# A change to a kernel

A Trainium2 kernel in raw Bass. Each change is traced through the code before it is run; then its result is given, and at the end why.

## The inputs

From the reference program:

~~~python
kernel_name = 'mk_xattn_ffn_d2_seqx_r4_5e1875'
~~~

The reference program's inputs, by name, type and shape:

~~~text
x: float32 [4, 512, 256]
ctx_1024: float32 [4, 512, 256]
L0_xattn_Wq: float32 [256, 16]
L0_xattn_bq: float32 [16]
L0_xattn_Wk: float32 [256, 16]
L0_xattn_bk: float32 [16]
L0_xattn_Wv: float32 [256, 16]
L0_xattn_bv: float32 [16]
L0_xattn_Wc: float32 [256, 256]
L0_xattn_bc: float32 [256]
L0_xattn_Wo: float32 [256, 256]
L0_xattn_bo: float32 [256]
L0_ffn_gate_w: float32 [8, 256]
L0_ffn_w_up: float32 [8, 512, 256]
L0_ffn_w_down: float32 [8, 256, 512]
L0_ffn_expert_bias: float32 [8]
L1_xattn_Wq: float32 [256, 256]
L1_xattn_bq: float32 [256]
L1_xattn_Wk: float32 [256, 256]
L1_xattn_bk: float32 [256]
L1_xattn_Wv: float32 [256, 256]
L1_xattn_bv: float32 [256]
L1_xattn_Wo: float32 [256, 256]
L1_xattn_bo: float32 [256]
L1_ffn_Wg: float32 [256, 12]
L1_ffn_Wup: float32 [12, 256, 1024]
L1_ffn_bup: float32 [12, 1024]
L1_ffn_Wdown: float32 [12, 1024, 256]
L1_ffn_bdown: float32 [12, 256]
~~~

## The kernel

This version passes the check below. Parts that the changes do not touch are left out, as marked.

~~~python
from contextlib import ExitStack
import numpy as np
import concourse.bass as bass
from concourse import mybir
F32 = mybir.dt.float32
F32R = mybir.dt.float32r
BF16 = mybir.dt.bfloat16
I32 = mybir.dt.int32
U32 = mybir.dt.uint32
ALU = mybir.AluOpType
ACT = mybir.ActivationFunctionType
AX = mybir.AxisListType
P = 128
B, S, D = 4, 512, 256
NT = B * S // P
TB = S // P
KC = D // P
NH = 16
DH = D // NH
HG = 4
SLOTW = 32
EPS = 1e-5
BT = 256
# ... lines 24 to 27 left out
C_ID, C_TRI, C_ONE, C_CAUSAL, C_HEAD, C_FOLD, C_IE, C_IB, C_SEL, C_PLACE, C_TOK, C_SPARE, C_END = np.cumsum(
    [0, P, P, P, P, 8, DH, E1, NB1, DH + 1, E1, 2 * NT, BT // P]).tolist()
ROOM = B * S + BT
R_TOK, R_EXP, R_W, RW = D, D + 1, D + 4, D + 8
def constants():
# ... lines 33 to 46 left out
    c[:, C_SPARE:C_END] = BT // P * p[:, None] + np.arange(BT // P)[None, :]
    return c
class Chain:
    def __init__(self, engine, sem):
        self.engine, self.sem, self.base, self.turn, self.per, self.n = engine, sem, 0, 0, 0, 0
    def enter(self, turn, per):
        self.base, self.turn, self.per, self.n = self.base + self.n, turn, per, 0
    def leave(self, turns):
        assert self.n == self.per, (self.n, self.per)
        self.base, self.turn, self.per, self.n = self.base + turns * self.per, 0, 0, 0
    def link(self, ins):
        self.n += 1
        ins.then_inc(self.sem, 1)
        self.engine.wait_ge(self.sem, self.turn * self.per + (self.base + self.n))
STOP = 9
RANKS, TOTALS = 128, 256
def build(nc, A, out):
    with ExitStack() as ctx:
        def sb(name, shape, dt=F32):
            return ctx.enter_context(nc.sbuf_tensor(name, shape, dt))
        def sem(name):
            return ctx.enter_context(nc.semaphore(name))
        bank = [ctx.enter_context(nc.psum_tensor(f"bank{i}", [P, 512], F32)) for i in range(8)]
        sorted_x = nc.dram_tensor("sorted_x", (E1 * ROOM + BT, RW), F32, kind="Internal").ap()
        token_y = nc.dram_tensor("token_y", (BT + K1 * B * S, D), F32, kind="Internal").ap()
        con = sb("con", [P, C_END])
        ident = con[:, C_ID:C_TRI]
        before = con[:, C_TRI:C_ONE]
# ... lines 75 to 111 left out
        slot = sb("slot", [P, TB, E1])
        work = sb("work", [P, TB, E1])
        wtop = sb("wtop", [P, K1, NT])
        wsum = sb("wsum", [P, NT])
# ... lines 116 to 127 left out
        with ExitStack() as scope:
            def ab(name, shape, dt=F32):
                return scope.enter_context(nc.sbuf_tensor(name, shape, dt))
# ... lines 131 to 137 left out
            PW = S * (TB + 1) // 2
# ... lines 139 to 149 left out
        with ExitStack() as scope:
            def mb(name, shape, dt=F32):
                return scope.enter_context(nc.sbuf_tensor(name, shape, dt))
# ... lines 153 to 157 left out
            wrow = mb("wrow", [P, BT // P, K0])
            destf = [mb(f"destf{i}", [P, BT // P]) for i in range(2)]
            desti = [mb(f"desti{i}", [P, BT // P], I32) for i in range(2)]
            ysb = [mb(f"ysb{i}", [P, 512]) for i in range(2)]
            bup = [mb(f"bup{i}", [P, H1 // P]) for i in range(2)]
# ... lines 163 to 166 left out
        with ExitStack() as scope:
            gat = scope.enter_context(nc.sbuf_tensor("gat", [P, NT, K1 * D], F32))
# ... lines 169 to 171 left out
        setup_done = sem("setup_done")
        dve_turn, sp_turn, pool_turn = sem("dve_turn"), sem("sp_turn"), sem("pool_turn")
        zeroed, gate_exp = sem("zeroed"), sem("gate_exp")
        fold_psum, fold_ready = sem("fold_psum"), sem("fold_ready")
# ... lines 176 to 193 left out
        for i in range(2):
# ... lines 195 to 197 left out
            moe.append({n: sem(f"{n}_{i}") for n in (
                "up_in", "down_in", "x_even", "x_odd", "bias_even", "bias_odd", "dbias_even", "dbias_odd",
                "x_set", "xt_psum", "x_high", "xT_ready", "up_high", "up_ready", "down_high", "down_ready",
                "up_psum", "relu_ready", "h_raw", "h_ready", "y_psum",
                "y_ready", "y_out", "y_stored")})
        block = ctx.enter_context(nc.Block())
        x_in = A["x"].rearrange("b (t p) d -> p (b t) d", p=P)
        out_v = out.rearrange("b (t p) d -> p (b t) d", p=P)
        def row(ap, n, parts=P):
            return ap.rearrange("(a n) -> a n", a=1).broadcast_to((parts, n)) if parts > 1 else ap.rearrange("(a n) -> a n", a=1)
        loads = [
            (con[:, :], A["con"]),
# ... lines 210 to 233 left out
        LAYERS = [dict(E=E0, K=K0, H=H0, NB=NB0, up=A["up0"], dn=A["dn0"]),
                  dict(E=E1, K=K1, H=H1, NB=NB1, up=A["up1"], dn=A["L1_ffn_Wdown"])]
        @block.sync
        def _(sp):
            for dst, src in loads:
                sp.dma_start(dst, src).then_inc(weights_in, 16)
            def ctx_load(b, layer):
                sp.dma_start(ctxT[:, :, :], A["ctxT"].rearrange("(c p) n -> p c n", p=P)[:, :, bass.ts(b, S)]).then_inc(ctx_in, 16)
            ctx_load(0, 0)
            sp.wait_ge(setup_done, 1)
            def zero_rows(row, s):
                sp.dma_start(sorted_x[bass.ds(row, BT), :].rearrange("(p r) d -> p r d", p=P), zeros[:, :, :]).then_inc(s, 16)
            for e in (E0, E1):
                zero_rows(e * ROOM, zeroed)
            with sp.Fori(1, B) as b:
                sp.wait_ge(v_ready, b)
                sp.sem_inc(sp_turn, 1)
                sp.wait_ge(qk_ready, 2 * b)
                sp.sem_inc(sp_turn, 1)
                ctx_load(b, 0)
            def expert_loads(i):
                L, M, R = LAYERS[i], moe[i], route[i]
                HT, NB = L["H"] // P, L["NB"]
                CH = HT // 2
                NW = KC * L["H"]
                def hold(s, value):
                    sp.wait_ge(s, value)
                    sp.sem_inc(sp_turn, 1)
                def expert(j):
                    return sp.value_load(owneri[0:1, bass.ds(j, 1)], min_val=0, max_val=L["E"] - 1)
                def load_x(j, par):
                    if not isinstance(j, int) or j >= 2:
                        hold(M["xt_psum"], j + (-1))
                    row = sp.value_load(starti[0:1, bass.ds(j, 1)], min_val=0, max_val=L["E"] * ROOM)
                    sp.dma_start(xsc[par][:, :, :], sorted_x[bass.ds(row, BT), :].rearrange("(i p) d -> p i d", p=P)).then_inc(M[("x_even", "x_odd")[par]], 16)
                def load_up(j, par):
                    first = isinstance(j, int)
                    e = expert(j)
                    if not first or j >= 1:
                        hold(M["up_ready"], 2 * j)
                    sp.dma_start(wraw[0][:, 0:NW].rearrange("p (c n) -> p c n", c=KC),
                                 L["up"][bass.ds(e, 1)].rearrange("a (c p) n -> p (a c) n", p=P)).then_inc(M["up_in"], 16)
                    if i == 1:
                        hold(M["h_raw"], j * CH if (not first or j) else CH)
                        sp.dma_start(bup[par][:, :], A["bup1T"][bass.ds(e, 1)].rearrange("a p n -> p (a n)")).then_inc(M[("bias_even", "bias_odd")[par]], 16)
                def load_down(j, par):
                    e = expert(j)
                    if not isinstance(j, int) or j >= 1:
                        hold(M["down_ready"], 2 * j)
                    sp.dma_start(wraw[1][:, 0:NW].rearrange("p (c n) -> p c n", c=HT),
                                 L["dn"][bass.ds(e, 1)].rearrange("a (c p) n -> p (a c) n", p=P)).then_inc(M["down_in"], 16)
                    return e
                def load_bias(j, par, e):
                    hold(M["y_ready"], j + 1)
                    if i == 1:
                        sp.dma_start(bdn[par][:, :], A["L1_ffn_bdown"][bass.ds(e, 1)].broadcast_to((P, D))).then_inc(M[("dbias_even", "dbias_odd")[par]], 16)
                sp.wait_ge(R["table_ready"], 1)
                for e in range(L["E"]):
                    zero_rows(sp.value_load(placei[0:1, e:e + 1], min_val=0, max_val=L["E"] * ROOM - BT), R["tails"])
                load_up(0, 0)
                e = load_down(0, 0)
                sp.wait_ge(R["scattered"], 16 * NT * L["K"])
                sp.wait_ge(R["tails"], 16 * L["E"])
                sp.wait_ge(zeroed, 32)
                load_x(0, 0)
                load_x(1, 1)
                load_bias(0, 0, e)
                load_up(1, 1)
                load_bias(1, 1, load_down(1, 1))
                load_x(2, 0)
                load_up(2, 0)
                def step(s, par, last=False):
                    if not last:
                        load_x(s + 3, 1 - par)
                    e = load_down(s + 2, par)
                    if not last:
                        load_up(s + 3, 1 - par)
                    load_bias(s + 2, par, e)
                with sp.Fori(0, (NB - 4) // 2) as t:
                    step(2 * t, 0)
                    step(2 * t + 1, 1)
                step(NB - 4, 0)
                step(NB - 3, 1, last=True)
                sp.wait_ge(M["y_out"], NB + 2)
                for b in range(B):
                    sp.dma_start(gat[:, b * TB:(b + 1) * TB, 0:L["K"] * D],
                                 token_y[BT + b * S * L["K"]:BT + (b + 1) * S * L["K"], :].rearrange(
                                     "(t p k) d -> p t (k d)", p=P, k=L["K"])).then_inc(R[f"gathered{b}"], 16)
            if STOP >= 2:
                expert_loads(0)
            if STOP >= 3:
                sp.wait_ge(route[0]["combined"], 1)
                ctx_load(0, 1)
                with sp.Fori(1, B) as b:
                    sp.wait_ge(k1_ready, 2 * b)
                    sp.sem_inc(sp_turn, 1)
                    sp.wait_ge(v1_ready, 2 * b)
                    sp.sem_inc(sp_turn, 1)
                    ctx_load(b, 1)
            if STOP >= 4:
                expert_loads(1)
        @block.tensor
        def _(pe):
            def ln_transposes(n, b, src, lo):
                pe.wait_ge(xn_ready, n + 1)
                for c in range(KC):
                    for t in range(TB):
                        last = pe.transpose(bank[lo + c][:, t * P:(t + 1) * P], src(t, c), ident)
                    last.then_inc(xt_psum, 1)
                pe.wait_ge(xnT_ready, 2 * n + 2)
            def gate(n, gw, E, bk):
                for t in range(TB):
                    for c in range(KC):
                        last = pe.matmul(bank[bk][:, t * E:(t + 1) * E], xnT[:, c, t * P:(t + 1) * P], gw[:, c, :],
                                         start=(c == 0), stop=(c == KC - 1))
                last.then_inc(logits_psum, 1)
            def ranks(i, b, bk):
                E = LAYERS[i]["E"]
                pe.wait_ge(route[i]["sel_ready"], b + 1)
                for t in range(TB):
                    at = bank[bk][:, RANKS + t * E:RANKS + (t + 1) * E]
                    for u in range(t + 1):
                        pe.matmul(at, before if u == t else ones, sel[:, u, 0:E], start=(u == 0), stop=(u == t))
                for u in range(TB):
                    last = pe.matmul(bank[bk][:, TOTALS:TOTALS + E], ones, sel[:, u, 0:E], start=(u == 0), stop=(u == TB - 1))
                last.then_inc(route[i]["rank_psum"], 1)
            pe.wait_ge(weights_in, 16 * len(loads))
            pe.wait_ge(setup_done, 1)
            for n in range(KC):
# ... lines 363 to 366 left out
            for c in range(KC):
                pe.matmul(bank[2][0:DH + 1, 0:D], wcT[:, c, :], wo0[:, c, :], start=(c == 0), stop=False)
            pe.matmul(bank[2][0:DH + 1, 0:D], con[0:1, C_SEL:C_PLACE], bo0[:, :], start=False, stop=True).then_inc(fold_psum, 1)
            pe.wait_ge(fold_ready, 2)
            with pe.Fori(0, B) as b:
                pe.wait_ge(ctx_in, b * 16 + 16)
                for c in range(KC):
# ... lines 374 to 379 left out
                last.then_inc(kv_psum, 1)
                ln_transposes(2 * b, b, lambda t, c: xnb[:, t, c * P:(c + 1) * P], 6)
                for c in range(KC):
                    last = pe.matmul(bank[0][0:DH, :], wq0[:, c, :], xnT[:, c, :], start=(c == 0), stop=(c == KC - 1))
# ... lines 384 to 386 left out
                for q in range(TB):
                    pe.matmul(bank[q][:, :], qT0[:, q * P:(q + 1) * P], kT0, start=True, stop=True).then_inc(scores0, 1)
                for q in range(TB):
                    pe.wait_ge(probs0, 4 * b + q + 1)
# ... lines 391 to 399 left out
                for q in range(TB):
                    last = pe.matmul(bank[1 + q // 2][:, (q % 2) * D:(q % 2 + 1) * D], oT0[:, q * P:(q + 1) * P], weff[:, :],
                                     start=True, stop=True)
                    if q % 2:
                        last.then_inc(attn0, 1)
                ln_transposes(2 * b + 1, b, lambda t, c: xnb[:, t, c * P:(c + 1) * P], 6)
                gate(b, gw0, E0, 3)
                ranks(0, b, 3)
            def experts(i):
                L, M, R = LAYERS[i], moe[i], route[i]
                HT, NB = L["H"] // P, L["NB"]
                CH = HT // 2
                PARTS = ((0, 0), (0, 1), (1, 0))
                pe.nop().then_inc(M["y_psum"], 2)
                pe.nop().then_inc(M["up_psum"], 2 * CH)
                def turn(j, par):
                    pe.wait_ge(M["x_set"], j + 1)
                    for c in range(KC):
                        for t in range(2):
                            last = pe.transpose(bank[0][:, c * BT + t * P:c * BT + (t + 1) * P],
                                                xsc[par][:, t, c * P:(c + 1) * P], ident)
                    last.then_inc(M["xt_psum"], 1)
                def up(j, par):
                    pe.wait_ge(M["xT_ready"], j + 1)
                    pe.wait_ge(M["up_ready"], 2 * j + 2)
                    for ch in range(CH):
                        pe.wait_ge(M["h_raw"], j * CH + (ch + 1))
                        for m in range(2):
                            h = 2 * ch + m
                            for c in range(KC):
                                for w, v in PARTS:
                                    last = pe.matmul(bank[1 + ch][:, m * BT:(m + 1) * BT],
                                                     wup[par][:, w, c * L["H"] + h * P:c * L["H"] + (h + 1) * P],
                                                     xT[par][:, v, c * BT:(c + 1) * BT],
                                                     start=(c == 0 and w + v == 0), stop=(c == KC - 1 and w == 1))
                        last.then_inc(M["up_psum"], 1)
                def down(j, par):
                    pe.wait_ge(M["down_ready"], 2 * j + 2)
                    pe.wait_ge(M["h_ready"], j * CH + (CH + 2))
                    pe.wait_ge(M["y_ready"], j + 1)
                    for t in range(2):
                        for h in range(HT):
                            for v, w in PARTS:
                                last = pe.matmul(bank[5 + par][:, t * D:(t + 1) * D],
                                                 hid[par][:, v, h * BT + t * P:h * BT + (t + 1) * P],
                                                 wdn[par][:, w, h * D:(h + 1) * D],
                                                 start=(h == 0 and w + v == 0), stop=(h == HT - 1 and v == 1))
                    last.then_inc(M["y_psum"], 1)
                turn(0, 0)
                up(0, 0)
                turn(1, 1)
                with pe.Fori(0, NB // 2 - 1) as t:
                    up(2 * t + 1, 1)
                    turn(2 * t + 2, 0)
# ... lines 454 to 462 left out
            if STOP >= 3:
                pe.nop().then_inc(pt1_psum, 6)
                pe.nop().then_inc(ot_psum, 2)
                with pe.Fori(0, B) as b:
# ... lines 467 to 472 left out
                    for k in range(TB):
# ... lines 474 to 476 left out
                        if k % 2:
                            last.then_inc(kv1_psum, 1)
                    ln_transposes(2 * b + 2 * B, b, lambda t, c: xnb[:, t, c * P:(c + 1) * P], 3)
                    for c in range(KC):
                        for kc in range(KC):
                            last = pe.matmul(bank[7 if c else 2][:, :], wq1[:, kc, c * P:(c + 1) * P], xnT[:, kc, :],
                                             start=(kc == 0), stop=(kc == KC - 1))
                        last.then_inc(q1_psum, 1)
# ... lines 485 to 487 left out
                    def scores(h):
                        c = h // 8
                        pe.wait_ge(kz_ready, b * NH + (h + 1))
                        for part, tiles in enumerate(((3,), (2,), (1, 0))):
                            pe.wait_ge(probs1, b * (3 * NH) + (3 * h + part + 1))
                            at = 0
                            for q in tiles:
                                w = (q + 1) * P
                                pe.matmul(bank[part][:, at:at + w], qT1[:, c, q * P:(q + 1) * P], kz[:, h, 0:w], start=True, stop=False)
                                last = pe.matmul(bank[part][:, at + q * P:at + w], ident_b[:, :], causal_b[:, :], start=False, stop=True)
                                at += w
                            last.then_inc(scores1, 1)
                    def turn_probs(h):
                        pe.wait_ge(probs1, b * (3 * NH) + (3 * h + 6))
                        pe.wait_ge(pt1_dve, b * NH + (h + 1))
                        for k in range(TB):
                            if k == 1:
                                pe.wait_ge(pt1_act, b * (2 * NH) + (2 * h + 2))
                            at = (k == 3) * 256
                            for q in range(k, TB):
                                src = p1[:, h % 2, QOFF[q] + k * P:QOFF[q] + (k + 1) * P]
                                last = pe.transpose(bank[3 + min(k, 2)][:, at + (q - k) * P:at + (q - k + 1) * P], src, ident)
                            if k != 2:
                                last.then_inc(pt1_psum, 1)
                    def values(g):
                        pe.wait_ge(pt1_dve, b * NH + (4 * g + 5))
                        pe.wait_ge(pt1_act, b * (2 * NH) + (8 * g + 10))
                        pe.wait_ge(ot_taken, b * 4 + (g + 1))
                        for k in range(TB):
                            for i in range(HG):
                                last = pe.matmul(bank[6][32 * i:32 * i + 32, k * P:S], v1[:, k, HG * g + i, :],
                                                 pT1[:, (g % 2) * HG + i, QOFF2[k]:QOFF2[k] + S - k * P],
                                                 start=(k == 0), stop=(k == TB - 1))
                        last.then_inc(ot_psum, 1)
                    def turn_out(g):
                        pe.wait_ge(ot_taken, b * 4 + (g + 2))
                        pe.wait_ge(o_taken, b * 4 + (g + 1))
                        for q in range(TB):
                            last = pe.transpose(bank[7][:, q * P:(q + 1) * P], oTs[:, q * P:(q + 1) * P], ident)
                        last.then_inc(o_psum, 1)
                    QOFF = {3: 0, 2: 512, 1: 896, 0: 1152}
# ... lines 529 to 546 left out
                    for q in range(TB):
# ... lines 548 to 550 left out
                        if q % 2:
                            last.then_inc(attn1, 1)
                    ln_transposes(2 * b + (2 * B + 1), b, lambda t, c: xnb[:, t, c * P:(c + 1) * P], 3)
                    gate(b, gw1, E1, 7)
                    ranks(1, b, 7)
# ... lines 556 to 558 left out
        def _(act):
            def ln_std(n):
                act.wait_ge(var_ready, n + 1)
                act.activation(std[:, :], mv[:, :, 1], ACT.Sqrt, bias=eps[:, :]).then_inc(std_ready, 1)
            def ln_turned(n, lo):
                for c in range(KC):
                    act.wait_ge(xt_psum, 2 * n + (c + 1))
                    act.activation(xnT[:, c, :], bank[lo + c][:, :], ACT.Copy).then_inc(xnT_ready, 1)
            act.wait_ge(setup_done, 1)
            with act.Fori(0, B) as b:
                act.wait_ge(kv_psum, 2 * b + 1)
                act.activation(kT0, bank[1][0:DH, :], ACT.Identity, bias=bk0[:, :]).then_inc(qk_ready, 1)
# ... lines 571 to 587 left out
                               scale=-1.0).then_inc(gate_exp, 1)
            def experts(i):
                L, M = LAYERS[i], moe[i]
                HT, NB = L["H"] // P, L["NB"]
                CH = HT // 2
                HALF = KC * L["H"] // 2
                def high_up(j, par, half):
                    if half == 0:
                        act.wait_ge(M["up_in"], j * 16 + 16)
                        act.wait_ge(M["up_psum"], j * CH + CH)
                    cols = slice(half * HALF, (half + 1) * HALF)
                    act.activation(wup[par][:, 0, cols], wraw[0][:, cols], ACT.Copy).then_inc(M["up_high"], 1)
                def high_down(j, par, half):
                    if half == 0:
                        act.wait_ge(M["down_in"], j * 16 + 16)
                        act.wait_ge(M["y_psum"], j + 1)
                    cols = slice(half * HALF, (half + 1) * HALF)
                    act.activation(wdn[par][:, 0, cols], wraw[1][:, cols], ACT.Copy).then_inc(M["down_high"], 1)
                def high_x(j, par):
                    act.wait_ge(M["xt_psum"], j + 1)
                    act.activation(xT[par][:, 0, :], bank[0][:, :], ACT.Copy).then_inc(M["x_high"], 1)
                def hidden(j, n, par, ch):
                    act.wait_ge(M["up_psum"], j * CH + (2 * CH + ch + 1))
                    act.wait_ge(M["h_ready"], j * CH + (ch + 1))
                    if i == 0:
                        act.activation(hraw[ch % 2][:, :], bank[1 + ch][:, :], ACT.Relu).then_inc(M["relu_ready"], 1)
                        act.wait_ge(M["relu_ready"], j * CH + (ch + 1))
                        act.activation(hraw[ch % 2][:, :], hraw[ch % 2][:, :], ACT.Square).then_inc(M["h_raw"], 1)
                    else:
                        if ch == 0:
                            act.wait_ge(M[("bias_even", "bias_odd")[par]], n * 16 + 16)
                        for m in range(2):
                            h = 2 * ch + m
                            last = act.activation(hraw[ch % 2][:, m * BT:(m + 1) * BT], bank[1 + ch][:, m * BT:(m + 1) * BT],
                                                  ACT.Gelu, bias=bup[par][:, h:h + 1])
                        last.then_inc(M["h_raw"], 1)
                def step(j, n, par, more=True):
                    work = [lambda: high_down(j + 1, 1 - par, 0), lambda: high_down(j + 1, 1 - par, 1)]
                    if more:
                        work += [lambda: high_up(j + 2, par, 0), lambda: high_up(j + 2, par, 1)]
                    for ch in range(CH):
                        for w in work[ch * len(work) // CH:(ch + 1) * len(work) // CH]:
                            w()
                        hidden(j + 1, n, 1 - par, ch)
                    if more:
                        high_x(j + 2, par)
                act.nop().then_inc(M["h_raw"], CH)
                high_up(0, 0, 0)
                high_up(0, 0, 1)
                high_x(0, 0)
                step(-1, 0, 1)
                with act.Fori(0, NB // 2 - 1) as t:
                    step(2 * t, t, 0)
                    step(2 * t + 1, t + 1, 1)
                step(NB - 2, NB // 2 - 1, 0, more=False)
            if STOP >= 2:
                experts(0)
            if STOP >= 3:
                act.nop().then_inc(probs1, 3)
                act.nop().then_inc(pt1_act, 2)
                act.nop().then_inc(ot_taken, 1)
                with act.Fori(0, B) as b:
                    for c in range(KC):
                        act.wait_ge(kv1_psum, 4 * b + (c + 1))
                        act.activation(kT1[:, c, :], bank[5 + c][:, :], ACT.Identity, bias=bk1[:, c:c + 1]).then_inc(k1_ready, 1)
                    ln_std(2 * b + 2 * B)
                    ln_turned(2 * b + 2 * B, 3)
                    for c in range(KC):
                        act.wait_ge(q1_psum, 2 * b + (c + 1))
                        act.activation(qT1[:, c, :], bank[7 if c else 2][:, :], ACT.Identity, bias=bq1[:, c:c + 1],
                                       scale=0.25).then_inc(q1_ready, 1)
                    QOFF = {3: 0, 2: 512, 1: 896, 0: 1152}
                    def exps(h):
                        act.wait_ge(pt1_psum, b * (3 * NH) + (3 * h + 3))
                        for part, tiles in enumerate(((3,), (2,), (1, 0))):
                            act.wait_ge(negmax1, b * (3 * NH) + (3 * h + part + 1))
                            at = 0
                            for q in tiles:
                                w = (q + 1) * P
                                last = act.activation(p1[:, h % 2, QOFF[q]:QOFF[q] + w], bank[part][:, at:at + w], ACT.Exp,
                                                      bias=negmax[:, h % 2, q:q + 1])
                                at += w
                            last.then_inc(probs1, 1)
                    def take_probs(h):
                        s = (h // HG % 2) * HG + h % HG
                        act.wait_ge(ot_psum, b * 4 + (h // HG + 1))
                        for part in (1, 2):
                            act.wait_ge(pt1_psum, b * (3 * NH) + (3 * h + part + 7))
                            at = 512 + (part - 1) * 384
                            act.activation(pT1[:, s, at:at + 384], bank[3 + part][:, 0:384], ACT.Copy).then_inc(pt1_act, 1)
                    def take_out(g):
                        act.wait_ge(ot_psum, b * 4 + (g + 3))
                        act.activation(oTs[:, :], bank[6][:, :], ACT.Copy).then_inc(ot_taken, 1)
# ... lines 681 to 702 left out
        def _(pool):
            def scatter(i):
                K, R = LAYERS[i]["K"], route[i]
                for b in range(B):
                    pool.wait_ge(R["slots_ready"], b + 1)
                    for t in range(b * TB, (b + 1) * TB):
                        for k in range(K):
                            pool.indirect_dma_start(sorted_x, bass.IndirectOffsetOnAxis(sloti[:, k, t:t + 1].bitcast(U32), 0),
                                                    xn[:, t, :], None).then_inc(R["scattered"], 16)
            def results(i):
                M = moe[i]
                pool.sem_inc(M["y_out"], 2)
                with pool.Fori(0, LAYERS[i]["NB"] // 2) as t:
                    for par in range(2):
                        pool.wait_ge(M["y_ready"], 2 * t + (par + 3))
                        pool.sem_inc(pool_turn, 1)
                        for r in range(2):
                            pool.indirect_dma_start(token_y, bass.IndirectOffsetOnAxis(desti[par][:, r:r + 1].bitcast(U32), 0),
                                                    ysb[par][:, r * D:(r + 1) * D], None).then_inc(M["y_stored"], 16)
                        pool.wait_ge(M["y_stored"], 64 * t + 32 * (par + 1))
                        pool.sem_inc(M["y_out"], 1)
            if STOP >= 2:
                scatter(0)
# ... lines 726 to 730 left out
        def _(dve):
            chn = Chain(dve, dve_step)
            def layer_norm(n, src, dsts):
                dve.sem_inc(dve_turn, 1)
                for t in range(TB):
                    last = dve.bn_stats(stats[:, t, :], src(t))
                chn.link(last)
                dve.sem_inc(dve_turn, 1)
                for t in range(TB):
                    last = dve.bn_aggr(mv[:, t, :], stats[:, t, :])
# ... lines 741 to 747 left out
            def router(i, b, bk):
                L, R = LAYERS[i], route[i]
                E, K = L["E"], L["K"]
                ts = bass.ds(b * TB, TB)
                lg, ky, se, sl, wk = (t[:, :, 0:E] for t in (logits, keys, sel, slot, work))
                psum = bank[bk][:, 0:TB * E].rearrange("p (t e) -> p t e", t=TB)
                if i == 0:
# ... lines 755 to 757 left out
                    chn.link(dve.tensor_tensor(lg, ky, eb0[:, :].unsqueeze(1).broadcast_to((P, TB, E)), ALU.add))
                else:
                    dve.wait_ge(logits_psum, b + (B + 1))
                    chn.link(dve.tensor_copy(lg, psum))
                dve.sem_inc(dve_turn, 1)
                for t in range(TB):
                    last = dve.max(top8[:, t, :], lg[:, t, :])
                chn.link(last)
                dve.sem_inc(dve_turn, 1)
                for t in range(TB):
                    last = dve.max_index(idx8[:, t, :], top8[:, t, :], lg[:, t, :])
# ... lines 769 to 786 left out
                dve.wait_ge(R["rank_psum"], b + 1)
                dve.sem_inc(dve_turn, 1)
                chn.link(dve.tensor_tensor(sl, bank[bk][:, RANKS:RANKS + TB * E].rearrange("p (t e) -> p t e", t=TB),
                                           place[:, 0:E].unsqueeze(1).broadcast_to((P, TB, E)), ALU.add))
# ... lines 791 to 795 left out
            def blocks(i):
                L, R = LAYERS[i], route[i]
                E, K, NB = L["E"], L["K"], L["NB"]
# ... lines 799 to 818 left out
                if i == 1:
# ... lines 820 to 826 left out
                    chn.link(dve.tensor_tensor(wtop[:, :, :], wtop[:, :, :], wsum[:, :].unsqueeze(1).broadcast_to((P, K1, NT)), ALU.mult))
                else:
                    dve.tensor_copy(place[:, :], con[:, C_PLACE:C_TOK])
            dve.memset(eps[:, :], EPS)
# ... lines 831 to 834 left out
            dve.memset(v0[:, :, DH:DH + 1], 1.0)
            dve.wait_ge(weights_in, 16 * len(loads))
            dve.tensor_copy(place[:, :], con[:, C_PLACE:C_TOK])
            dve.tensor_copy(zeros[:, :, R_TOK], con[:, C_SPARE:C_END])
# ... lines 839 to 846 left out
            dve.tensor_copy(weff[:, :], bank[2][0:DH + 1, 0:D]).then_inc(fold_ready, 1)
            with dve.Fori(0, B) as b:
                chn.enter(b, STEPS_ATTN0)
                tile = lambda t: x[:, bass.ds(b * TB + t, 1), :].rearrange("p a d -> p (a d)")
                ntile = lambda t: xn[:, bass.ds(b * TB + t, 1), 0:D].rearrange("p a d -> p (a d)")
                layer_norm(2 * b, tile, [lambda t: xnb[:, t, :]])
                dve.wait_ge(kv_psum, 2 * b + 2)
                dve.tensor_tensor(v0[:, :, 0:DH], bank[2][:, 0:TB * DH].rearrange("p (k d) -> p k d", k=TB),
                                  bv0[:, :].unsqueeze(1).broadcast_to((P, TB, DH)), ALU.add).then_inc(v_ready, 1)
                for q in range(TB):
                    dve.wait_ge(scores0, 4 * b + q + 1)
                    dve.tensor_reduce(negmax[:, 0, q:q + 1], bank[q][:, :], AX.X, ALU.max, negate=True).then_inc(negmax0, 1)
                dve.wait_ge(pt0_psum, b + 1)
                for k in range(2, 4):
                    dve.tensor_copy(pT0[:, k, :], bank[4 + k][:, :]).then_inc(pt0_dve, 1)
                dve.wait_ge(probs0, 4 * b + 4)
                chn.link(dve.reciprocal(rinv[:, :], rowsum[:, :]))
                for q in range(TB):
                    if q % 2 == 0:
                        dve.wait_ge(attn0, 2 * b + (q // 2 + 1))
                    last = dve.scalar_tensor_tensor(tile(q), bank[1 + q // 2][:, (q % 2) * D:(q % 2 + 1) * D],
                                                    rinv[:, q:q + 1], tile(q), ALU.mult, ALU.add)
                chn.link(last)
                layer_norm(2 * b + 1, tile, [ntile, lambda t: xnb[:, t, :]])
                router(0, b, 3)
            chn.leave(B)
            def experts(i):
                L, M, R = LAYERS[i], moe[i], route[i]
                HT, NB = L["H"] // P, L["NB"]
                CH = HT // 2
                HALF = KC * L["H"] // 2
                dve.nop().then_inc(M["y_ready"], 2)
                dve.nop().then_inc(M["h_ready"], 2)
                def low_up(j, par, half):
                    cols = slice(half * HALF, (half + 1) * HALF)
                    dve.wait_ge(M["up_high"], 2 * j + (half + 1))
                    dve.tensor_tensor(wup[par][:, 1, cols], wraw[0][:, cols], wup[par][:, 0, cols].bitcast(F32),
                                      ALU.subtract).then_inc(M["up_ready"], 1)
                def low_down(j, par, half):
                    cols = slice(half * HALF, (half + 1) * HALF)
                    dve.wait_ge(M["down_high"], 2 * j + (half + 1))
                    dve.tensor_tensor(wdn[par][:, 1, cols], wraw[1][:, cols], wdn[par][:, 0, cols].bitcast(F32),
                                      ALU.subtract).then_inc(M["down_ready"], 1)
                def low_x(j, par):
                    dve.wait_ge(M["x_high"], j + 1)
                    dve.tensor_tensor(xT[par][:, 1, :], bank[0][:, :], xT[par][:, 0, :].bitcast(F32), ALU.subtract).then_inc(M["xT_ready"], 1)
                def hidden(j, par, ch):
                    cols = slice(ch * 512, (ch + 1) * 512)
                    dve.wait_ge(M["h_raw"], j * CH + (CH + ch + 1))
                    dve.wait_ge(M["y_psum"], j + 1)
                    chn.link(dve.tensor_copy(hid[par][:, 0, cols], hraw[ch % 2][:, :]))
                    dve.tensor_tensor(hid[par][:, 1, cols], hraw[ch % 2][:, :], hid[par][:, 0, cols].bitcast(F32),
                                      ALU.subtract).then_inc(M["h_ready"], 1)
                def set_x(j, n, par, first=False):
                    if not first:
                        dve.wait_ge(M["y_out"], j + (-1))
                        dve.sem_inc(dve_turn, 1)
                        dve.tensor_copy(desti[par][:, :], destf[par][:, :])
                    dve.wait_ge(M[("x_even", "x_odd")[par]], n * 16 + 16)
                    dve.sem_inc(dve_turn, 1)
                    chn.link(dve.tensor_tensor(mine[:, :, :], xsc[par][:, :, R_EXP:R_EXP + K1],
                                               owner[:, bass.ds(j, 1)].unsqueeze(2).broadcast_to((P, 2, K1)), ALU.is_equal))
                    last = dve.tensor_tensor(destf[par][:, :], mine[:, :, 1], xsc[par][:, :, R_TOK], ALU.add)
                    if i == 0:
                        chn.link(dve.tensor_tensor(wrow[:, :, :], mine[:, :, 0:K0], xsc[par][:, :, R_W:R_W + K0], ALU.mult))
                        chn.link(dve.tensor_tensor(wrow[:, :, 0], wrow[:, :, 0], wrow[:, :, 1], ALU.add))
                        dve.tensor_tensor(xsc[par][:, :, 0:D], xsc[par][:, :, 0:D],
                                          wrow[:, :, 0:1].broadcast_to((P, 2, D)), ALU.mult).then_inc(M["x_set"], 1)
                    else:
                        chn.link(last)
                        dve.scalar_tensor_tensor(destf[par][:, :], mine[:, :, 2], 2.0, destf[par][:, :], ALU.mult,
                                                 ALU.add).then_inc(M["x_set"], 1)
                def take_y(j, n, par):
                    dve.wait_ge(M["y_psum"], j + 3)
                    if i == 0:
                        last = dve.tensor_copy(ysb[par][:, :], bank[5 + par][:, :])
                    else:
                        dve.wait_ge(M[("dbias_even", "dbias_odd")[par]], n * 16 + 16)
                        last = dve.tensor_tensor(ysb[par][:, :].rearrange("p (i d) -> p i d", i=2),
                                                 bank[5 + par][:, :].rearrange("p (i d) -> p i d", i=2),
                                                 bdn[par][:, :].unsqueeze(1).broadcast_to((P, 2, D)), ALU.add)
                    last.then_inc(M["y_ready"], 1)
                def step(j, n, par, first=False, more=True):
                    work = [lambda: low_down(j + 1, 1 - par, 0), lambda: low_down(j + 1, 1 - par, 1)]
                    if more:
                        work += [lambda: low_up(j + 2, par, 0), lambda: low_up(j + 2, par, 1)]
                    else:
                        dve.wait_ge(M["y_out"], NB)
                        dve.tensor_copy(desti[par][:, :], destf[par][:, :])
                    for ch in range(CH):
                        for w in work[ch * len(work) // CH:(ch + 1) * len(work) // CH]:
                            w()
                        hidden(j + 1, 1 - par, ch)
                        if more and ch == 0:
                            set_x(j + 2, n + 1, par, first=first)
                    if more:
                        low_x(j + 2, par)
                    if not first:
                        take_y(j, n, par)
                set_x(0, 0, 0, first=True)
                low_up(0, 0, 0)
                low_up(0, 0, 1)
                low_x(0, 0)
                step(-1, -1, 1, first=True)
                with dve.Fori(0, NB // 2 - 1) as t:
                    chn.enter(t, 2 * (CH + (3 if i == 0 else 2)))
                    step(2 * t, t, 0)
                    step(2 * t + 1, t, 1)
                chn.leave(NB // 2 - 1)
                step(NB - 2, NB // 2 - 1, 0, more=False)
                dve.wait_ge(M["y_out"], NB + 1)
                dve.tensor_copy(desti[1][:, :], destf[1][:, :])
                take_y(NB - 1, NB // 2 - 1, 1)
            def combine(i):
                L, R = LAYERS[i], route[i]
                K = L["K"]
                for t in range(NT):
                    if t % TB == 0:
                        dve.wait_ge(R[f"gathered{t // TB}"], 16)
                    for k in range(K):
                        g = gat[:, t, k * D:(k + 1) * D]
                        if i == 0:
                            last = dve.tensor_tensor(x[:, t, :], x[:, t, :], g, ALU.add)
                        else:
                            last = dve.scalar_tensor_tensor(x[:, t, :], g, wtop[:, k, t:t + 1], x[:, t, :], ALU.mult, ALU.add)
                        if k < K - 1:
                            chn.link(last)
                    last.then_inc(R["combined"], 1)
                dve.wait_ge(R["combined"], NT)
            if STOP >= 2:
                blocks(0)
                experts(0)
                combine(0)
            if STOP >= 3:
                dve.memset(v1[:, :, :, :], 0.0).then_inc(v1_cleared, 1)
                dve.wait_ge(v1_cleared, 1)
                dve.memset(v1[:, :, :, DH:DH + 1], 1.0)
                dve.nop().then_inc(pt1_dve, 1)
                dve.nop().then_inc(o_taken, 1)
                with dve.Fori(0, B) as b:
                    chn.enter(b, STEPS_ATTN1)
                    tile = lambda t: x[:, bass.ds(b * TB + t, 1), :].rearrange("p a d -> p (a d)")
                    ntile = lambda t: xn[:, bass.ds(b * TB + t, 1), 0:D].rearrange("p a d -> p (a d)")
                    layer_norm(2 * b + 2 * B, tile, [lambda t: xnb[:, t, :]])
                    for k in range(2):
                        dve.wait_ge(kv1_psum, 4 * b + (3 + k))
                        for j in range(2):
                            last = dve.tensor_tensor(v1[:, 2 * k + j, :, 0:DH],
                                                     bank[k][:, j * D:(j + 1) * D].rearrange("p (h d) -> p h d", h=NH),
# ... lines 996 to 1000 left out
                    def maxima(h):
                        for part, tiles in enumerate(((3,), (2,), (1, 0))):
                            dve.wait_ge(scores1, b * (3 * NH) + (3 * h + part + 1))
                            at = 0
                            for q in tiles:
                                w = (q + 1) * P
                                last = dve.tensor_reduce(negmax[:, h % 2, q:q + 1], bank[part][:, at:at + w], AX.X, ALU.max, negate=True)
                                at += w
                            last.then_inc(negmax1, 1)
                    def take_probs(h):
                        s = (h // HG % 2) * HG + h % HG
                        dve.wait_ge(ot_psum, b * 4 + (h // HG + 1))
                        dve.wait_ge(pt1_psum, b * (3 * NH) + (3 * h + 7))
                        dve.tensor_copy(pT1[:, s, 0:512], bank[3][:, :]).then_inc(pt1_dve, 1)
                    def normalise(g):
                        dve.wait_ge(o_psum, b * 4 + (g + 1))
                        o = bank[7][:, :].rearrange("p (q i d) -> p q i d", q=TB, i=HG)
                        chn.link(dve.reciprocal(orec[:, :, :], o[:, :, :, DH]))
                        dve.tensor_tensor(o1[:, :, g * HG * DH:(g + 1) * HG * DH].rearrange("p q (i d) -> p q i d", i=HG),
                                          o[:, :, :, 0:DH], orec[:, :, :].unsqueeze(3).broadcast_to((P, TB, HG, DH)),
                                          ALU.mult).then_inc(o_taken, 1)
# ... lines 1022 to 1036 left out
                    chn.link(last)
                    layer_norm(2 * b + (2 * B + 1), tile, [ntile, lambda t: xnb[:, t, :]])
                    router(1, b, 7)
                chn.leave(B)
            if STOP >= 4:
                blocks(1)
# ... lines 1043 to 1046 left out
def kernel(**inputs):
    import numpy as np
    import concourse.bacc as bacc
    from concourse import mybir as mb
    from concourse.bass_utils import run_bass_kernel_spmd as run
    a = {k: np.ascontiguousarray(v) for k, v in inputs.items()}
    a["con"] = constants()
# ... lines 1054 to 1060 left out
    a["bk1T"] = np.ascontiguousarray(a.pop("L1_xattn_bk").reshape(KC, P).T)
    nc = bacc.Bacc("TRN2", target_bir_lowering=False, num_devices=1)
    aps = {k: nc.dram_tensor(f"in_{k}", v.shape, mb.dt.from_np(v.dtype), kind="ExternalInput").ap() for k, v in a.items()}
    out = nc.dram_tensor("out_0", (B, S, D), F32, kind="ExternalOutput").ap()
    build(nc, aps, out)
    r = run(nc, [{f"in_{k}": v for k, v in a.items()}], core_ids=[0])
    return r.results[0]["out_0"]
~~~

## The check

Each version is built for the chip and then run in the instruction-level simulator with its race detector on. The run must end, and the outputs must be finite and agree with the reference within bounds. A version can fail by a data race, a semaphore race, a deadlock, NaN or inf, wrong values, a read of memory that it has not written, or a refusal by the build. The simulator fills memory that was never written with NaN and refuses most reads of bytes that still belong to an earlier tile.

## Change 1, to the kernel above

~~~diff
--- before.py
+++ after.py
@@ -282,38 +282,39 @@
                         hold(M["down_ready"], 2 * j)
                     sp.dma_start(wraw[1][:, 0:NW].rearrange("p (c n) -> p c n", c=HT),
                                  L["dn"][bass.ds(e, 1)].rearrange("a (c p) n -> p (a c) n", p=P)).then_inc(M["down_in"], 16)
-                    return e
-                def load_bias(j, par, e):
-                    hold(M["y_ready"], j + 1)
+                def load_bias(j, par):
                     if i == 1:
+                        e = expert(j)
+                        hold(M["y_ready"], j + 1)
                         sp.dma_start(bdn[par][:, :], A["L1_ffn_bdown"][bass.ds(e, 1)].broadcast_to((P, D))).then_inc(M[("dbias_even", "dbias_odd")[par]], 16)
                 sp.wait_ge(R["table_ready"], 1)
                 for e in range(L["E"]):
                     zero_rows(sp.value_load(placei[0:1, e:e + 1], min_val=0, max_val=L["E"] * ROOM - BT), R["tails"])
                 load_up(0, 0)
-                e = load_down(0, 0)
+                load_down(0, 0)
                 sp.wait_ge(R["scattered"], 16 * NT * L["K"])
                 sp.wait_ge(R["tails"], 16 * L["E"])
                 sp.wait_ge(zeroed, 32)
                 load_x(0, 0)
                 load_x(1, 1)
-                load_bias(0, 0, e)
+                load_bias(0, 0)
                 load_up(1, 1)
-                load_bias(1, 1, load_down(1, 1))
+                load_down(1, 1)
                 load_x(2, 0)
                 load_up(2, 0)
                 def step(s, par, last=False):
                     if not last:
                         load_x(s + 3, 1 - par)
-                    e = load_down(s + 2, par)
+                    load_down(s + 2, par)
                     if not last:
                         load_up(s + 3, 1 - par)
-                    load_bias(s + 2, par, e)
+                    load_bias(s + 1, 1 - par)
                 with sp.Fori(0, (NB - 4) // 2) as t:
                     step(2 * t, 0)
                     step(2 * t + 1, 1)
                 step(NB - 4, 0)
                 step(NB - 3, 1, last=True)
+                load_bias(NB - 1, 1)
                 sp.wait_ge(M["y_out"], NB + 2)
                 for b in range(B):
                     sp.dma_start(gat[:, b * TB:(b + 1) * TB, 0:L["K"] * D],
@@ -897,11 +898,13 @@
                     chn.link(dve.tensor_copy(hid[par][:, 0, cols], hraw[ch % 2][:, :]))
                     dve.tensor_tensor(hid[par][:, 1, cols], hraw[ch % 2][:, :], hid[par][:, 0, cols].bitcast(F32),
                                       ALU.subtract).then_inc(M["h_ready"], 1)
+                def set_dest(j, par):
+                    dve.wait_ge(M["y_out"], j + 1)
+                    dve.sem_inc(dve_turn, 1)
+                    dve.tensor_copy(desti[par][:, :], destf[par][:, :])
                 def set_x(j, n, par, first=False):
                     if not first:
-                        dve.wait_ge(M["y_out"], j + (-1))
-                        dve.sem_inc(dve_turn, 1)
-                        dve.tensor_copy(desti[par][:, :], destf[par][:, :])
+                        set_dest(j + (-2), par)
                     dve.wait_ge(M[("x_even", "x_odd")[par]], n * 16 + 16)
                     dve.sem_inc(dve_turn, 1)
                     chn.link(dve.tensor_tensor(mine[:, :, :], xsc[par][:, :, R_EXP:R_EXP + K1],
@@ -926,36 +929,38 @@
                                                  bank[5 + par][:, :].rearrange("p (i d) -> p i d", i=2),
                                                  bdn[par][:, :].unsqueeze(1).broadcast_to((P, 2, D)), ALU.add)
                     last.then_inc(M["y_ready"], 1)
-                def step(j, n, par, first=False, more=True):
-                    work = [lambda: low_down(j + 1, 1 - par, 0), lambda: low_down(j + 1, 1 - par, 1)]
-                    if more:
-                        work += [lambda: low_up(j + 2, par, 0), lambda: low_up(j + 2, par, 1)]
-                    else:
-                        dve.wait_ge(M["y_out"], NB)
-                        dve.tensor_copy(desti[par][:, :], destf[par][:, :])
+                def step(j, n, par, first=False, taken=True, more=True):
+                    low_down(j + 1, 1 - par, 0)
+                    low_down(j + 1, 1 - par, 1)
+                    if taken:
+                        take_y(j + (-1), n if par else n + (-1), 1 - par)
+                    if not more:
+                        set_dest(j, par)
+                    ups = [lambda: low_up(j + 2, par, 0), lambda: low_up(j + 2, par, 1)] if more else []
                     for ch in range(CH):
-                        for w in work[ch * len(work) // CH:(ch + 1) * len(work) // CH]:
-                            w()
+                        if ch:
+                            for w in ups[(ch - 1) * 2 // (CH - 1):ch * 2 // (CH - 1)]:
+                                w()
                         hidden(j + 1, 1 - par, ch)
                         if more and ch == 0:
                             set_x(j + 2, n + 1, par, first=first)
                     if more:
                         low_x(j + 2, par)
-                    if not first:
-                        take_y(j, n, par)
                 set_x(0, 0, 0, first=True)
                 low_up(0, 0, 0)
                 low_up(0, 0, 1)
                 low_x(0, 0)
-                step(-1, -1, 1, first=True)
-                with dve.Fori(0, NB // 2 - 1) as t:
-                    chn.enter(t, 2 * (CH + (3 if i == 0 else 2)))
+                step(-1, -1, 1, first=True, taken=False)
+                step(0, 0, 0, taken=False)
+                step(1, 0, 1)
+                with dve.Fori(1, NB // 2 - 1) as t:
+                    chn.enter(t + (-1), 2 * (CH + (3 if i == 0 else 2)))
                     step(2 * t, t, 0)
                     step(2 * t + 1, t, 1)
-                chn.leave(NB // 2 - 1)
+                chn.leave(NB // 2 - 2)
                 step(NB - 2, NB // 2 - 1, 0, more=False)
-                dve.wait_ge(M["y_out"], NB + 1)
-                dve.tensor_copy(desti[1][:, :], destf[1][:, :])
+                take_y(NB - 2, NB // 2 - 1, 0)
+                set_dest(NB - 1, 1)
                 take_y(NB - 1, NB // 2 - 1, 1)
             def combine(i):
                 L, R = LAYERS[i], route[i]
~~~

### Trace

1. Hunks in order.
 - SP `load_bias`: the expert read and the `y_ready` hold now sit under `i == 1`, and `load_down` returns nothing. The prologue keeps only `load_bias(0, 0)`, `step(s)` issues `load_bias(s + 1, 1 - par)`, and a tail `load_bias(NB - 1, 1)` is new. Touches `bdn`, `owneri`, `dbias_*`, `sp_turn`.
 - DVE `set_dest(j, par)`: factored out of `set_x`, touches `desti`, `destf`, `y_out`.
 - DVE `step`: both `low_down` halves come first, then `take_y(j - 1)`, with `low_up` spread over ch >= 1. Touches banks 5 and 6, `ysb`, `y_ready`, `wup`, `wdn`.
 - DVE driver: steps 0 and 1 are peeled, the loop runs from 1, `chn.enter(t + (-1), ...)`, `leave(NB // 2 - 2)`, new tail.

2. Is each block taken once? Step 1 takes 0. Loop steps j = 2..NB-3 take 1..NB-4. Step NB-2 takes NB-3, and the tail takes NB-2 and NB-1. `y_ready` starts at 2 and ends at NB+2, and Pool's last wait (t = NB/2-1, par 1) is NB+2. The counts agree.

3. Bias index n in `take_y(j + (-1), n if par else n + (-1), 1 - par)`. Step 1 (n 0, par 1) gives block 0, n 0, even. Loop t=1, step 2 gives block 1, n 0, odd; step 3 gives block 2, n 1, even. Step NB-2 gives block NB-3, n NB/2-2, odd. Each n is the block number halved.

4. SP bias loads: the prologue issues 0; steps s = 0..NB-3 issue 1..NB-2; the tail issues NB-1. Parity: s=0 par 0 gives parity 1; s=NB-3 par 1 gives parity 0; the tail is odd. Can a load overwrite `bdn[par]` before its reader? It waits `y_ready >= j + 1`, which with the initial 2 means `take_y(j-2)` completed. `expert(j)` reads `owneri` after `table_ready`, as `load_down` does for the same j, so NB-1 is within the already used range.

5. Could the later `take_y` deadlock against that hold? SP step s waits `y_ready >= s + 2`, meaning `take_y(s-1)`, which is in DVE step s right after `low_down(s+1)`. The inputs of DVE step s are x(s+2), down(s+1) and up(s+2). They come from SP step s-1, before its bias load, so nothing in DVE step s waits on SP step s's hold. `take_y(s-1)` in layer 1 needs `load_bias(s-1)`, from SP step s-2, which itself waits only for `take_y(s-3)` in DVE step s-2. The old index s + 2 would have needed `take_y(s)`, now one step later; the shift to s + 1 matches. At the tail, `load_bias(NB-1)` needs `take_y(NB-3)`, in step NB-2, ahead of `take_y(NB-1)`.

6. Does PE still advance? `down(j)` waits `y_ready >= j + 1`, meaning `take_y(j-2)`, in DVE step j-1. `down_ready` 2j+2 and `h_ready` j*CH+CH+2 also come from DVE step j-1. In that step, `take_y(j-2)` waits on PE only for `down(j-2)`, which ACT's `high_down(j)` already demanded (`y_psum >= j + 1`) before `low_down(j)` could start. PE's driver is partly left out (lines 454 to 462); the printed part shows up(1), turn(2) at loop entry. `turn(j+2)` needs `set_x(j+2)`, which is in DVE step j and not behind `take_y(j)`.

7. Moving both `low_down` halves forward: does the second wait on ACT work that needs a later DVE instruction? Taking CH=4, ACT does high_down 0, hidden 0, high_down 1, hidden 1. ACT hidden(j+1,0) waits `h_ready >= (j+1)*4 + 1`, which with the initial 2 needs only the previous step's chunk 2. Its PE input `up(j+1)` uses `low_up(j+1)` from step j-1. No cycle there. Taking CH=2, both high halves precede hidden 0.

8. `ups[(ch - 1) * 2 // (CH - 1):ch * 2 // (CH - 1)]`: CH=4 gives 0:0, 0:1, 1:2; CH=2 gives 0:2. CH=1 would drop the ups, but H0 and H1 are left out. `hraw[ch % 2]` with the two-slot credit in `h_ready` is sound only for even CH, so the printed protocol excludes 1. Waits for CH=4: DVE's low_up 0 before chunk 2 needs ACT's high_up 0 after hidden 1; low_up 1 before chunk 3 needs ACT hidden 2, whose slot was freed by DVE chunk 0. Both are already satisfied.

9. `desti` and `ysb` reuse. `set_dest(j)` waits `y_out >= j + 1`; y_out is j+1 once block j-2 is stored (2 + (j-2) + 1). It runs in step j, before `take_y(j)` in step j+1, so both buffers are free before being written, and Pool sees `desti` before `y_ready` reaches j+3. Block 0: `set_dest(0)` in step 0 waits 1 against initial 2. At the end: `set_dest(NB-2, 0)` waits NB-1 (block NB-4 stored), then `take_y(NB-2)`, then `set_dest(NB-1, 1)` waits NB (block NB-3), whose take is earlier in step NB-2. `set_dest` reads `destf[par]` before `set_x` overwrites it; its writer is two steps back with chain waits between.

10. Moving `take_y` also removed its `y_psum >= j + 3` wait from the end of step j. Who relied on it? `hid` writes have their own `y_psum` wait. `wdn` low writes follow ACT's. `wup` follows `up_psum` through `up_high`. `xT[par][:, 1]` waits `x_high` j+3, which follows turn(j+2), issued after up(j); the Trainium skill says matmuls complete in program order. Banks: `take_y(j-1)` reads bank 5+(1-par) while `down(j)` may write bank 5+par, and `down(j+1)` is gated by `y_ready` j+2.

11. Layer 0 loses the `y_ready` hold on SP. It guarded only `bdn`, unused there; `wraw` and `xsc` loads keep `down_ready`, `up_ready` and `xt_psum` holds. The gather into `gat` waits `y_out >= NB + 2`, all blocks stored.

12. Chain: links per step remain CH plus 3 or 2. Peeled steps use turn 0 with growing n; `enter` folds n into base. Trip t=1 has turn 0, trip NB/2-2 has turn NB/2-3, and `leave` adds NB/2-2 turns. That equals the trip count of `Fori(1, NB // 2 - 1)`. x waits: step 1's set_x(3, 1) wants 32 on `x_odd`, the second odd load.

13. The riskiest access is the late read of banks 5 and 6 with the `ysb` and `bdn` reuse around it; PE's `pe.wait_ge(M["y_ready"], j + 1)`, `set_dest`'s `y_out` wait and the re-indexed `load_bias(s + 1, 1 - par)` close it. No fault was found; the remaining risk is in omitted lines. The forecast is a pass.

Verdict before the run: it passes the check (chance of passing: 90 in 100).

### Result

The version deadlocked.

~~~text
DeadlockException: Deadlock detected!
simulate(): machine quiescent with 9 timeline(s) still parked — deadlock:
  Core 0: DVE waits for ACT, ACT waits for DVE.
  The program has branches, so an instruction said to be still to come may never run.
  Core 0: DVE is stuck at I-5673 (TensorTensor, kernel.py:889): down_high_1 (Sem216) is 71 and must be >= 72. ACT I-3693 (Activation, kernel.py:606) would add 1, but comes 2 instructions after I-3691, where ACT is stuck.
  Core 0: ACT is stuck at I-3691 (Activation, kernel.py:622): h_ready_1 (Sem221) is 142 and must be >= 143. DVE I-5684 (TensorTensor, kernel.py:899) would add 1, but comes 7 instructions after I-5673, where DVE is stuck; 3 more instructions would add to it.
  Core 0: SP is stuck at I-1183 (EventSemaphore, just before kernel.py:289): y_ready_1 (Sem223) is 35 and must be >= 36. DVE I-5676 (TensorTensor, kernel.py:928) would add 1, but comes 2 instructions after I-5673, where DVE is stuck; 2 more instructions would add to it.
  Core 0: PL is stuck at I-4024 (EventSemaphore, just before kernel.py:721): y_ready_1 (Sem223) is 35 and must be >= 36. DVE I-5676 (TensorTensor, kernel.py:928) would add 1, but comes 2 instructions after I-5673, where DVE is stuck; 2 more instructions would add to it.
  Core 0: PE is stuck at I-2860 (EventSemaphore, just 
~~~

## Trying a fix

DVE waits at line 889 for `down_high_1` 72, which is 2 * 35 + 2: block 35, second half. ACT, stuck at line 622, wants `h_ready_1` 143 = 35 * 4 + 3, so CH is 4, chunk 2, block 35; with the initial 2 it needs DVE's chunk 0. The last ACT step has only two work items, and `ch * len(work) // CH` puts them before chunks 1 and 3. The second `high_down` therefore follows chunk 2. The change put both `low_down` calls before `hidden` on DVE, which closes the cycle. SP and Pool only wait behind it; PE's line is cut. A repair must issue the second high half before chunk 2. Fixing ACT's slices at four items does that and keeps the new DVE order.

~~~diff
--- before.py
+++ after.py
@@ -628,5 +628,5 @@
                         work += [lambda: high_up(j + 2, par, 0), lambda: high_up(j + 2, par, 1)]
                     for ch in range(CH):
-                        for w in work[ch * len(work) // CH:(ch + 1) * len(work) // CH]:
+                        for w in work[ch * 4 // CH:(ch + 1) * 4 // CH]:
                             w()
                         hidden(j + 1, n, 1 - par, ch)
~~~

With CH 4 the last ACT step now issues the high halves before chunks 0 and 1, as every other step does; with CH 2 both precede chunk 0. Neither needs a DVE chunk of block 35. The first half's waits are met by the load of block 35 and by `down(33)`, both ahead of DVE's last step. Increment counts stay the same. The tail after the stall has not yet been run, so a hidden race there is the remaining, small risk. Chance of passing: 90 in 100.

The patched version passed the check.

The run bears out that ACT's order in its last step, set against the moved `low_down`, closed the cycle, and the tail finishes; the patched version was not run on a chip. The patch cures the cycle and keeps the whole change. Half 0 now precedes chunk 0 in the last step, so that chunk also waits for its inputs. By the printed waits, moving DVE's second `low_down` behind chunk 0 there would also do (not run), so the sentence above that a repair must issue the second high half before chunk 2 is too strong. The place of `down(33)` in the forecast is likely, since PE's driver lines are left out.

## Why change 1 failed

The code's waits decide it, with each engine issuing in order: the Trainium skill's "PSUM — Partial Sum Buffer" states that the ScalarE and VectorE queues are strict FIFO. Before the change DVE sliced its own `work` as ACT did, so its second half also came after chunk 2. A chip would hang too (not run): "Debugging Trainium Hangs" lists unsatisfiable semaphore waits as a cause.

The trace in hindsight. Step 7 went wrong. It asked whether the second `low_down` waits on ACT work that needs a later DVE instruction. For CH=4 it answered with "high_down 0, hidden 0, high_down 1, hidden 1". That is the order only for a four-item list. With `more=False` the slices are 0:0, 0:1, 1:1, 1:2. The last step, `step(NB - 2, NB // 2 - 1, 0, more=False)`, was never traced by hand against ACT.

The credit had been counted correctly; setting it beside the final ACT order shows the cycle. H1 is left out, but the step took CH=4 as a case itself. With CH=2 the cycle does not arise, but step 7's "both high halves precede hidden 0" is also false for the last step: its two-item list gives high 0, hidden 0, high 1, hidden 1, and the credit of 2 covers both chunks. Step 13 then placed the remaining risk in omitted lines, while the two step functions that form the cycle were printed.

The `y_ready` and `set_dest` arithmetic of steps 2 and 9 holds.

To carry over. When a change moves waits forward on one of two engines that share a chunk schedule, rerun the partner's slice arithmetic for every list length, especially the last step with fewer items, and compare each wait with the chunk credit.
